# A change to a kernel

A Trainium2 kernel in raw Bass. Each change is traced through the code before it is run; then its result is given, and at the end why.

## The inputs

From the reference program:

~~~python
kernel_name = 'mk_conv_attn_hybrid_d2_conv_nchw256_r2_6672eb'
~~~

The reference program's inputs, by name, type and shape:

~~~text
x: float32 [8, 128, 32, 32]
L0_conv_Wq: float32 [64, 128]
L0_conv_bq: float32 [64]
L0_conv_Wk: float32 [64, 128]
L0_conv_bk: float32 [64]
L0_conv_Wv: float32 [64, 128]
L0_conv_bv: float32 [64]
L0_conv_Wo: float32 [128, 64]
L0_conv_bo: float32 [128]
L1_attn_W_in: float32 [584, 128]
L1_attn_conv_w: float32 [320, 4]
L1_attn_conv_b: float32 [320]
L1_attn_dt_bias: float32 [8]
L1_attn_A_log: float32 [8]
L1_attn_Dp: float32 [8]
L1_attn_gnorm_w: float32 [256]
L1_attn_norm_w: float32 [128]
L1_attn_W_out: float32 [128, 256]
L1_ffn_router_w: float32 [8, 128]
L1_ffn_w1: float32 [8, 128, 128]
L1_ffn_b1: float32 [8, 128]
L1_ffn_w2: float32 [8, 128, 128]
L1_ffn_b2: float32 [8, 128]
~~~

## The kernel

This version passes the check below. Parts that the changes do not touch are left out, as marked.

~~~python
from contextlib import ExitStack
import concourse.bass as bass
from concourse import mybir
ALU = mybir.AluOpType
ACT = mybir.ActivationFunctionType
F32 = mybir.dt.float32
F32R = mybir.dt.float32r
AX_X = mybir.AxisListType.X
AX_XY = mybir.AxisListType.XY
P = 128
BANK = 512
def hybrid_kernel(nc, x, wqk, bqk, wv, bv_rows, wo2, bo, ident, fold, group_mean,
# ... lines 13 to 15 left out
    B, C, N = x.shape
    DK = bqk.shape[0] // 2
    DV = wv.shape[1]
    NT = N // P
# ... lines 20 to 22 left out
    DI = wout.shape[1] * P
    NH = dt_bias.shape[1]
    HD = DI // NH
    DS = 32
    DCONV = conv_w.shape[2]
# ... lines 28 to 30 left out
    GN2_EPS = 1e-5
    NE = w1.shape[1]
    EXPERT_STEPS = 18
    with ExitStack() as ctx:
        def sb(name, shape, dt=F32):
            return ctx.enter_context(nc.sbuf_tensor(name, shape, dt))
# ... lines 37 to 47 stand in the diff
        neg_one = sb("neg_one", [P, NT])
        X = sb("X", [P, B, N])
        gst = sb("gst", [P, B, 2, 6])
# ... lines 51 to 59 left out
        n_w = sb("n_w", [P, 1])
        cw = sb("cw", [P, 3, DCONV])
        cb = sb("cb", [P, 3])
# ... lines 63 to 69 stand in the diff
        ones_f = sb("ones_f", [P, P])
        lhs_c = [sb(f"lhs_c{u}", [P, NT, P], F32R) for u in range(2)]
        rhs_c = [sb(f"rhs_c{u}", [P, NH, P], F32R) for u in range(2)]
        A = ExitStack()
        M = ExitStack()
        def asb(name, shape, dt=F32):
            return A.enter_context(nc.sbuf_tensor(name, shape, dt))
        def msb(name, shape, dt=F32):
            return M.enter_context(nc.sbuf_tensor(name, shape, dt))
# ... lines 79 to 92 left out
        o_n = asb("o_n", [P, NT, DV])
        w_z = asb("w_z", [P, DI + NH])
        w_x = asb("w_x", [P, 3, P])
# ... lines 96 to 101 stand in the diff
        xh = msb("xh", [P, N], F32R)
        xl = msb("xl", [P, N], F32R)
# ... lines 104 to 107 left out
        rs = msb("rs", [P, 2, NT])
# ... lines 109 to 117 stand in the diff
        dte = msb("dte", [P, NT * NH])
        dtw = msb("dtw", [P, NT * NH])
        dtl = msb("dtl", [P, NT * NH])
# ... lines 121 to 148 stand in the diff
        M.close()
# ... lines 150 to 261 left out
        m_z_ready = sem("m_z_ready")
# ... lines 263 to 265 left out
        m_silu_ready = sem("m_silu_ready")
# ... lines 267 to 271 left out
        m_x_gathered = sem("m_x_gathered")
# ... lines 273 to 286 stand in the diff
        m_out_product = sem("m_out_product")
        m_square_mean_ready = sem("m_square_mean_ready")
        m_rms_ready = sem("m_rms_ready")
# ... lines 290 to 298 stand in the diff
        a_exp_ready = sem("a_exp_ready")
        m_softplus_step = sem("m_softplus_step")
        m_factors_ready = sem("m_factors_ready")
        m_wend_ready = sem("m_wend_ready")
        attention_done = sem("attention_done")
        stat_groups = [(0, 1), (1, 2), (2, B)]
        S = [ps[:, 0:2, :], ps[:, 2:4, :]]
        T = ps[:, 4:6, :]
# ... lines 307 to 316 stand in the diff
            body(0, 0, True, False)
# ... lines 318 to 330 left out
        def _(sp):
# ... lines 332 to 351 left out
            def decay_rows(b, u, first, last):
                sp.wait_ge(m_rows_ready, b + 1)
                sp.sem_inc(wait_carrier, 1)
                if not first:
                    sp.wait_ge(m_decay_product, NT * (b - 1) + 1)
                    sp.sem_inc(wait_carrier, 1)
                for part, src in ((0, cth), (1, ctl)):
                    sp.dma_start(cum_dram[u, part], src[:].bitcast(F32)).then_inc(m_rows_written, 16)
                sp.wait_ge(m_rows_written, 32 * (b + 1))
                for part in range(2):
                    rows = cum_dram[u, part].rearrange("(c h) t -> c h t", h=NH)
                    sp.dma_start(rhs_c[u][NT * part:NT * part + NT].bitcast(F32), rows).then_inc(m_rows_read, 16)
# ... lines 364 to 370 stand in the diff
            sp.wait_ge(m_x_updated, B - 1)
            sp.sem_inc(out_free, 2)
            for dst, src in expert_loads:
                sp.dma_start(dst[:], src).then_inc(e_weights_loaded, 16)
            with sp.Fori(0, B // 2) as i:
                for u in range(2):
                    b = 2 * i + u
                    sp.wait_ge(e_out_ready, b + 1)
                    sp.dma_start(out[b], o_ch[u][:]).then_inc(out_stored, 16)
                    sp.wait_ge(out_stored, 16 * (b + 1))
# ... lines 381 to 386 stand in the diff
            for n, (b0, b1) in enumerate(stat_groups):
# ... lines 388 to 390 left out
            def heads(t):
                return t.rearrange("p (h d) -> p h d", h=NH)
            def per_head(t):
                return t.rearrange("p (h o) -> p h o", o=1).to_broadcast([t.shape[0], NH, HD])
            def norms(b, u):
# ... lines 396 to 398 left out
                pool.wait_ge(m_rstd_ready, b + 1)
# ... lines 400 to 420 stand in the diff
            root_at, norms_at = 0, 0.5
            def beside(b, u, first, last, slot):
                if slot == root_at and not first:
                    root(b - 1)
                if slot == norms_at and not last:
# ... lines 426 to 447 stand in the diff
                        start_sum(0, 0)
            def norm(b, u):
# ... lines 450 to 452 left out
                nc.gpsimd.tensor_tensor(enb[:], ers[:], emv[:, :, 0], ALU.mult).then_inc(e_shift_ready, 1)
                pool.wait_ge(e_shift_ready, 2 * b + 1)
                nc.gpsimd.tensor_tensor(enb[:], enb[:], neg_one[:], ALU.mult).then_inc(e_shift_ready, 1)
            def start_sum(b, u):
# ... lines 457 to 459 left out
                nc.gpsimd.tensor_tensor(acc[u][:].rearrange("p t c -> p (t c)"), X[:, b, :],
                                        un[:].rearrange("p t c -> p (t c)"), ALU.add).then_inc(e_sum_started, 1)
            def experts(b, u, first, last):
                if not last:
                    norm(b + 1, 1 - u)
# ... lines 465 to 470 stand in the diff
        @block.tensor
        def _(pe):
# ... lines 473 to 543 left out
            def beside(b, u, first, last, slot):
                if not first:
                    for quarter in range(4):
                        if late_pv[quarter] == slot:
                            pv(b - 1, 1 - u, 1, quarter)
                    if slot == fold_at:
                        fold_parts(b - 1)
                    if slot == out_at:
                        out_projection(b - 1)
                if not last:
                    if slot == projections_at:
                        projections(b + 1)
                    if slot == values_at:
                        values(b + 1)
                    for quarter in range(4):
                        if early_pv[quarter] == slot:
                            pv(b, u, 0, quarter)
# ... lines 561 to 579 left out
            def cols(banks, t, w):
                q = BANK // w
                return banks[:, t // q, (t % q) * w:(t % q + 1) * w]
# ... lines 583 to 625 left out
            def gates(b, u, g, h):
                if h == 0:
# ... lines 628 to 633 stand in the diff
                c = slice(g * P, (g + 1) * P)
                last = split((lo_banks, hi_banks)[g][:, h, :], (w_zh[:, c], w_zl[:, c]), (xh[:, r], xl[:, r]))
                if h == 1:
                    last.then_inc(m_z_product, 1)
            def turn_x(b, u, g):
# ... lines 639 to 645 stand in the diff
                pe.wait_ge(m_conv_ready, 3 * b + 2)
                nc.tensor.matmul(lo_banks[:, 0, 0:64], tri_f[:], dec_a[:], start=True, stop=True)
                nc.tensor.matmul(lo_banks[:, 0, 64:128], ones_f[:], dec_a[:], start=True, stop=True)
                nc.tensor.matmul(lo_banks[0:64, 1, 0:P], dec_a[:], tri_f[:], start=True,
                                 stop=True).then_inc(m_cumulated, 1)
            def turn_b(b, u):
                pe.wait_ge(m_silu_ready, 3 * b + 3)
# ... lines 653 to 666 stand in the diff
                    pe.wait_ge(m_rows_read, 64 * (b + 1))
                if not (first and c == 0):
                    pe.wait_ge(m_decay_ready, NT * b + c)
                for h in range(2):
                    done = nc.tensor.matmul(ps[:, 4 + h, :], lhs_c[u][:, c, :],
# ... lines 672 to 693 stand in the diff
            def out_product(b):
                pe.wait_ge(m_gated_ready, NT * b + NT)
                if not isinstance(b, int) or b < B - 1:
# ... lines 697 to 702 left out
            def scan(b, u, first, last):
                for c in range(NT):
                    if c == 0:
                        decay(b, u, 0, first)
                        if not first:
                            pe.wait_ge(m_gated_ready, NT * b)
                            sum_of_squares(b - 1, NT - 2)
                            sum_of_squares(b - 1, NT - 1)
# ... lines 711 to 754 stand in the diff
                        pe.wait_ge(m_x_gathered, 3 * B)
# ... lines 756 to 881 left out
        def _(act):
# ... lines 883 to 903 left out
            def beside(b, u, first, last, slot):
                if slot == o_copy_at and not first:
                    copy_o(b - 1)
                if slot == q_high_at and not last:
                    q_high(b + 1, 1 - u)
                if slot == k_high_at and not last:
                    k_high(b + 1, 1 - u)
# ... lines 911 to 931 left out
            def two(t):
                return t.rearrange("p (a n) -> p a n", a=2)
# ... lines 934 to 943 left out
            def shortcut(b, u):
                act.wait_ge(m_normed, b + 1)
                if not isinstance(b, int) or b > 1:
                    act.wait_ge(m_x_updated, b - 1)
                    act.wait_ge(m_gated_ready, NT * (b - 1))
# ... lines 949 to 952 left out
            def high(b, u):
                act.wait_ge(m_normed_turned, b + 1)
                nc.scalar.activation(two(xh[:]), by_picture(b, hi_banks), ACT.Copy).then_inc(m_xh_ready, 1)
# ... lines 956 to 962 stand in the diff
                nc.scalar.activation(dtp[:].rearrange("p t k h -> p (t k h)"), lo_banks[:, 0, 0:2 * NT * NH],
                                     ACT.Copy).then_inc(m_dt_copied, 1)
            def silus(b, u):
                for g in range(2):
                    act.wait_ge(m_z_product, 3 * b + 2 + g)
# ... lines 968 to 977 stand in the diff
                nc.scalar.activation(dte[:], dta[:], ACT.Exp, scale=-1.0).then_inc(m_softplus_step, 1)
                act.wait_ge(m_softplus_step, 2 * b + 1)
                nc.scalar.activation(dtl[:], dte[:], ACT.Ln, bias=1.0).then_inc(m_softplus_step, 1)
            def gather_x(b, u):
                for g in range(2):
                    act.wait_ge(m_x_turned, 3 * b + g + 1)
                    nc.scalar.activation(xs[u][:, :, g * P:(g + 1) * P].rearrange("p (a t) c -> p a t c", a=2),
                                         (lo_banks, hi_banks)[g].rearrange("p a (t c) -> p a t c", c=P),
# ... lines 986 to 992 stand in the diff
                                     ACT.Copy).then_inc(m_x_gathered, 1)
# ... lines 994 to 1000 stand in the diff
                    act.wait_ge(m_y_product, NT * b + c - 1)
                nc.scalar.activation(dcy[c % 2][:].rearrange("p (a h) t -> p a (h t)", a=2), ps[:, 4:6, :],
                                     ACT.Exp).then_inc(m_decay_ready, 1)
# ... lines 1004 to 1037 left out
            def token_norm(b):
# ... lines 1039 to 1042 left out
                for t in range(NT):
                    last = nc.scalar.activation(un[:, t, :], X[:, b, t * P:(t + 1) * P], ACT.Identity,
                                                bias=enb[:, t:t + 1], scale=ers[:, t:t + 1])
# ... lines 1046 to 1052 left out
            def gelu(b, n):
# ... lines 1054 to 1056 left out
                nc.scalar.activation(hid[n % 2][:], ps[:, 4 + n % 2, :], ACT.Gelu,
                                     bias=b1_f[:, n // 2:n // 2 + 1]).then_inc(e_hidden_ready, 1)
# ... lines 1059 to 1096 left out
        def _(dve):
# ... lines 1098 to 1109 left out
            def moments(n):
# ... lines 1111 to 1113 left out
                nc.vector.tensor_tensor(gE[:, b, 1], gE[:, b, 1], gmv[:, b, 1], ALU.add).then_inc(moments_ready, 1)
            def variances(n):
# ... lines 1116 to 1121 left out
                nc.vector.tensor_scalar(gvar[:, b], gvar[:, b], 0.0, GN_EPS, ALU.max, ALU.add).then_inc(var_ready, 1)
            def prepare_mamba():
                dve.wait_ge(mamba_weights_loaded, 16 * (len(loads) - 9 + 2))
                link(nc.vector.tensor_scalar(w_z[:], w_z[:], n_w[:, 0:1], None, ALU.mult))
# ... lines 1126 to 1131 stand in the diff
                    nc.vector.tensor_copy(lhs_c[u][:].rearrange("p c t -> p (c t)"), cst_f[:, 0, :])
                    done = nc.vector.tensor_copy(rhs_c[u][:].rearrange("p c t -> p (c t)"), cst_f[:, 1, :])
                link(done)
# ... lines 1135 to 1140 left out
            def normalize(b, n):
                dve.wait_ge(rstd_ready, n + 1)
                nc.vector.tensor_scalar(xn[:].rearrange("p (r c) -> p r c", r=R),
                                        X[:, b, :].rearrange("p (c r) -> p r c", r=R), gm[:, b, 0:1],
                                        grs[:, bass.ds(b, 1)], ALU.subtract, ALU.mult).then_inc(xn_ready, 1)
# ... lines 1146 to 1185 left out
            def beside(b, u, first, last, slot):
                if not first:
                    if slot == divide_at:
                        divide(b - 1, 1 - u)
                    if slot == residual_at:
                        residual(b - 1)
                if not last:
                    if slot == normalize_at:
                        normalize(b + 1, 1 if first else 2)
                    if slot == q_low_at:
                        q_low(b + 1, 1 - u)
                    if slot == k_low_at:
                        k_low(b + 1, 1 - u)
                    if slot == v_at:
                        v_parts(b + 1, 1 - u)
# ... lines 1201 to 1231 left out
            def two(t):
                return t.rearrange("p (a n) -> p a n", a=2)
            def heads(t):
                return t.rearrange("p (h d) -> p h d", h=NH)
            def per_head(t, d=HD):
                return t.rearrange("p (h o) -> p h o", o=1).to_broadcast([t.shape[0], NH, d])
            def tile(t, banks=lo_banks):
                return banks[:, t // 4, (t % 4) * P:(t % 4 + 1) * P]
            def front(b, u):
                n = [0]
                xf = dtr[:].rearrange("p c h -> p (c h)")
                df = dts[u][:].rearrange("p c h -> p (c h)")
# ... lines 1244 to 1247 left out
                def statistics():
# ... lines 1249 to 1258 left out
                    nc.vector.scalar_tensor_tensor(bve[:, 1, :], bve[:, 0, :], F32_EPS, bmv[:, :, 1],
                                                   ALU.mult, ALU.add).then_inc(m_var_ready, 1)
# ... lines 1261 to 1264 left out
                def conv(g, k):
                    rows = P if g < 2 else 2 * DS
# ... lines 1267 to 1275 stand in the diff
                        ins.then_inc(m_conv_ready, 1)
# ... lines 1277 to 1284 left out
                def softplus(half):
# ... lines 1286 to 1291 left out
                    else:
                        step(nc.vector.tensor_tensor(dtc[:], dtc[:], dti[:], ALU.mult))
                        step(nc.vector.tensor_tensor(dtl[:], dtl[:], dtc[:], ALU.add))
                        step(nc.vector.scalar_tensor_tensor(df, xf, 0.0, dtl[:], ALU.max, ALU.add))
                        nc.vector.tensor_tensor(dec_a[:].rearrange("p (c h) -> p c h", h=NH), dts[u][:],
                                                a_neg[:].rearrange("p (o h) -> p o h", o=1).to_broadcast([P, NT, NH]),
# ... lines 1298 to 1304 stand in the diff
                    step(nc.vector.tensor_copy(cth[:], ps[0:64, 1, 0:P]))
                    nc.vector.tensor_tensor(ctl[:], ps[0:64, 1, 0:P], cth[:].bitcast(F32),
                                            ALU.subtract).then_inc(m_rows_ready, 1)
                    nc.vector.tensor_tensor(ein[:, 1, :], ps[:, 0, 64:128], ein[:, 0, :],
# ... lines 1309 to 1315 stand in the diff
                    dve.wait_ge(m_inner_product, b + 1)
                    nc.vector.tensor_tensor(g_sb[u][:], hi_banks.rearrange("p a (t s) -> p (a t) s", s=P),
                                            tri_f[:].rearrange("p (o s) -> p o s", o=1).to_broadcast([P, NT, P]),
                                            ALU.mult).then_inc(m_inner_ready, 1)
# ... lines 1320 to 1325 left out
            def mixed(b, u, c):
                dve.wait_ge(m_decay_ready, NT * b + c + 1)
# ... lines 1328 to 1333 stand in the diff
                                        ALU.add).then_inc(m_square_mean_ready, 1)
            def output(b, u):
                dve.wait_ge(m_rms_ready, b + 1)
                dve.wait_ge(m_out_product, b + 1)
# ... lines 1338 to 1345 left out
            def scan(b, u, first, last):
# ... lines 1347 to 1353 left out
                for c in range(NT):
                    if c == 0:
# ... lines 1356 to 1377 stand in the diff
                    if c == 1 and not first:
                        output(b - 1, 1 - u)
                    run_at(parts, c)
                    dve.wait_ge(m_y_product, NT * b + c + 1)
                    dve.wait_ge(m_z_ready, 2 * b + 2)
# ... lines 1383 to 1390 stand in the diff
            def split_weights():
# ... lines 1392 to 1511 left out
def kernel(**inputs):
# ... lines 1513 to 1516 left out
    a = {
# ... lines 1518 to 1525 left out
        "fold": np.tile(np.eye(64, dtype=np.float32), (2, 1)),
# ... lines 1527 to 1531 left out
    rows = np.arange(32)
# ... lines 1533 to 1542 left out
    a |= {
# ... lines 1544 to 1546 left out
        "conv_w": cwt[order].reshape(3, 128, 4).transpose(1, 0, 2),
# ... lines 1548 to 1554 stand in the diff
        "ones": np.ones((128, 128), np.float32),
        "sel_rows": np.concatenate([(sel * full).astype(np.float32).reshape(32, 1024), none,
# ... lines 1557 to 1568 left out
    for name in _INS:
        v = np.ascontiguousarray(a[name])
        arrays[f"in_{name}"] = v
        args.append(nc.dram_tensor(f"in_{name}", v.shape, mybir.dt.from_np(v.dtype), kind="ExternalInput").ap())
# ... lines 1573 to 1576 left out
~~~

## The check

Each version is built for the chip and then run in the instruction-level simulator with its race detector on. The run must end, and the outputs must be finite and agree with the reference within bounds. A version can fail by a data race, a semaphore race, a deadlock, NaN or inf, wrong values, a read of memory that it has not written, or a refusal by the build. The simulator fills memory that was never written with NaN and refuses most reads of bytes that still belong to an earlier tile.

## Change 1, to the kernel above

~~~diff
--- before.py
+++ after.py
@@ -37,11 +37,7 @@
         def sem(name):
             return ctx.enter_context(nc.semaphore(name))
         ps = ctx.enter_context(nc.psum_tensor("ps", [P, 8, BANK], F32))
-        w_qk = sb("w_qk", [P, 2 * DK])
         b_qk = sb("b_qk", [P, 1])
-        w_v = sb("w_v", [P, DV])
-        b_v = sb("b_v", [P, DV])
-        w_o = sb("w_o", [P, P])
         b_o = sb("b_o", [P, 1])
         id_f = sb("id_f", [P, P])
         neg_half = sb("neg_half", [P, 2 * NT])
@@ -63,7 +59,9 @@
         w_dt = sb("w_dt", [P, 2, NH], F32R)
         dtb = sb("dtb", [P, NH])
         a_neg = sb("a_neg", [P, NH])
-        dsk = sb("dsk", [P, NH])
+        d_col = sb("d_col", [P, 2])
+        d_diag = sb("d_diag", [P, 2, P])
+        decf = sb("decf", [P, 2, DS, NT - 1])
         w_out = sb("w_out", [P, 2, P])
         g_w = sb("g_w", [P, 2])
         tri_f = sb("tri_f", [P, P])
@@ -96,6 +94,10 @@
         cst_f = asb("cst_f", [P, 2, N])
         fold_f = asb("fold_f", [P, DV])
         gmean = asb("gmean", [P, P])
+        w_qk = asb("w_qk", [P, 2 * DK])
+        w_v = asb("w_v", [P, DV])
+        b_v = asb("b_v", [P, DV])
+        w_o = asb("w_o", [P, P])
         A.close()
         xc = msb("xc", [P, N])
         xt = msb("xt", [P, NT, P])
@@ -109,9 +111,7 @@
         rp1 = msb("rp1", [P, NT])
         rnb = msb("rnb", [P, 2, NT])
         res = [msb("res0", [P, NT, P])]
-        cacc = msb("cacc", [P, 3, N])
-        xst = msb("xst", [P, 2, N])
-        b_t = msb("b_t", [DS, N])
+        cacc = [msb("cacc0", [P, 3, N])]
         dtp = msb("dtp", [P, NT, 2, NH])
         dtr = msb("dtr", [P, NT, NH])
         dta = msb("dta", [P, NT * NH])
@@ -121,28 +121,27 @@
         dtc = msb("dtc", [P, NT * NH])
         dti = msb("dti", [P, NT * NH])
         dec_a = msb("dec_a", [P, NT * NH])
-        ein = msb("ein", [P, 3, NT * NH])
+        ein = msb("ein", [P, 2, NT * NH])
+        cacc.append(msb("cacc1", [P, 3, N]))
+        c_rep = msb("c_rep", [P, N])
+        expc = msb("expc", [NT * NH, P])
         xs = [msb(f"xs{u}", [P, NT, DI]) for u in range(2)]
         zs = [msb(f"zs{u}", [P, 2, N]) for u in range(2)]
-        c_t = [msb(f"c_t{u}", [DS, N]) for u in range(2)]
+        c_dec = [msb(f"c_dec{u}", [P, NT, 2, P]) for u in range(2)]
         b_tok = [msb(f"b_tok{u}", [P, NT, DS]) for u in range(2)]
         g_sb = [msb(f"g_sb{u}", [P, NT, P]) for u in range(2)]
         res.append(msb("res1", [P, NT, P]))
         dts = [msb(f"dts{u}", [P, NT, NH]) for u in range(2)]
         wend = [msb(f"wend{u}", [P, NT, NH]) for u in range(2)]
-        eo = [msb(f"eo{u}", [P, 3, NT * NH]) for u in range(2)]
+        eo = [msb(f"eo{u}", [P, NT * NH]) for u in range(2)]
         cth = msb("cth", [NT * NH, P], F32R)
         ctl = msb("ctl", [NT * NH, P], F32R)
         dcy = [msb(f"dcy{u}", [P, NH, P]) for u in range(2)]
         mix = dcy
         xdt = [msb(f"xdt{u}", [P, DI]) for u in range(2)]
-        xw = [msb(f"xw{u}", [P, DI]) for u in range(2)]
-        xsk = [msb(f"xsk{u}", [P, DI]) for u in range(2)]
-        state = [msb(f"state{u}", [DS, DI]) for u in range(2)]
-        sdec = msb("sdec", [DS, DI])
-        yof = [msb(f"yof{u}", [P, DI]) for u in range(2)]
-        yo2 = [msb(f"yo2_{u}", [P, DI]) for u in range(2)]
-        sqt = msb("sqt", [P, 2, N])
+        xw = msb("xw", [P, NT - 1, DI])
+        state = msb("state", [P, 2, DS, NT - 1])
+        sqt = msb("sqt", [P, 4, 2, P])
         sve = msb("sve", [P, NT])
         srs = msb("srs", [P, NT])
         y_t = msb("y_t", [P, 2, N])
@@ -273,14 +272,18 @@
         m_inner_product = sem("m_inner_product")
         m_inner_ready = sem("m_inner_ready")
         m_rows_read = sem("m_rows_read")
-        m_skip_ready = sem("m_skip_ready")
+        m_row_factors_ready = sem("m_row_factors_ready")
+        m_row_factors_written = sem("m_row_factors_written")
+        m_row_factors_spread = sem("m_row_factors_spread")
+        m_c_spread = sem("m_c_spread")
+        m_decf_ready = sem("m_decf_ready")
+        m_c_decayed = sem("m_c_decayed")
         m_decay_product = sem("m_decay_product")
         m_decay_ready = sem("m_decay_ready")
         m_mix_ready = sem("m_mix_ready")
         m_xdt_ready = sem("m_xdt_ready")
         m_xw_ready = sem("m_xw_ready")
-        m_state_decayed = sem("m_state_decayed")
-        m_state_product = sem("m_state_product")
+        m_increments_product = sem("m_increments_product")
         m_state_ready = sem("m_state_ready")
         m_y_product = sem("m_y_product")
         m_square_ready = sem("m_square_ready")
@@ -290,9 +293,6 @@
         m_x_updated = sem("m_x_updated")
         m_dve_step = sem("m_dve_step")
         m_rstd_ready = sem("m_rstd_ready")
-        m_carried_product = sem("m_carried_product")
-        m_carried_ready = sem("m_carried_ready")
-        m_carried_skip_ready = sem("m_carried_skip_ready")
         m_gated_ready = sem("m_gated_ready")
         m_squares_summed = sem("m_squares_summed")
         m_dt_copied = sem("m_dt_copied")
@@ -307,10 +307,11 @@
         O = ps[:, 6:8, :]
         lo_banks, hi_banks = ps[:, 0:2, :], ps[:, 2:4, :]
         cum_dram = nc.dram_tensor("cum_dram", (2, 2, NT * NH, P), F32, kind="Internal").ap()
+        exp_dram = nc.dram_tensor("exp_dram", (2, NT * NH, P), F32, kind="Internal").ap()
         block = ctx.enter_context(nc.Block())
         loads = [(w_qk, wqk), (b_qk, bqk), (w_v, wv), (b_v, bv_rows), (w_o, wo2), (b_o, bo),
                  (id_f, ident), (fold_f, fold), (gmean, group_mean), (w_z, wz), (w_x, wx), (n_w, norm_w),
-                 (cw, conv_w), (cb, conv_b), (dtb, dt_bias), (a_neg, a_log), (dsk, d_skip), (w_out, wout),
+                 (cw, conv_w), (cb, conv_b), (dtb, dt_bias), (a_neg, a_log), (d_col, d_skip), (w_out, wout),
                  (g_w, gnorm_w), (tri_f, tri), (ones_f, ones)]
         expert_loads = [(w1_f, w1), (w2_f, w2), (b1_f, b1), (b2_f, b2_blocks), (rw_f, router), (iota, iota8)]
         def scanned(engine, body):
@@ -364,7 +365,27 @@
                     rows = cum_dram[u, part].rearrange("(c h) t -> h c t", h=NH)
                     r0 = 2 * NT + NH * part
                     sp.dma_start(lhs_c[u][r0:r0 + NH].bitcast(F32), rows).then_inc(m_rows_read, 16)
+                sp.wait_ge(m_row_factors_ready, b + 1)
+                sp.dma_start(exp_dram[u], expc[:]).then_inc(m_row_factors_written, 16)
+                sp.wait_ge(m_row_factors_written, 16 * (b + 1))
+                for h in range(4):
+                    rows = exp_dram[u].rearrange("(o k h) t -> h o k t", o=1, h=4)[h].to_broadcast([DS, 2 * NT, P])
+                    dst = c_dec[u][h * DS:(h + 1) * DS].rearrange("p c g t -> p (c g) t")
+                    sp.dma_start(dst, rows).then_inc(m_row_factors_spread, 16)
                 sp.wait_ge(m_rows_read, 64 * (b + 1))
+                sp.sem_inc(wait_carrier, 1)
+                sp.wait_ge(m_silu_ready, 3 * b + 3)
+                sp.sem_inc(wait_carrier, 1)
+                if not first:
+                    sp.wait_ge(m_c_decayed, 2 * b)
+                    sp.sem_inc(wait_carrier, 1)
+                    sp.wait_ge(m_inner_product, b)
+                    sp.sem_inc(wait_carrier, 1)
+                for h in range(4):
+                    sp.dma_start(c_rep[h * DS:(h + 1) * DS], cacc[u][DS:2 * DS, 2, :]).then_inc(m_c_spread, 16)
+                sp.wait_ge(m_row_factors_spread, 64 * (b + 1))
+                sp.sem_inc(wait_carrier, 1)
+                sp.wait_ge(m_c_spread, 64 * (b + 1))
                 sp.sem_inc(wait_carrier, 1)
             scanned(sp, decay_rows)
             sp.wait_ge(m_inner_ready, B)
@@ -381,6 +402,7 @@
                     sp.sem_inc(out_free, 1)
         @block.gpsimd
         def _(pool):
+            nc.gpsimd.memset(decf[:], 0.0)
             nc.gpsimd.memset(neg_one[:], -1.0)
             nc.gpsimd.memset(neg_half[:], -0.5).then_inc(consts_set, 1)
             pool.wait_ge(consts_set, 1)
@@ -400,21 +422,40 @@
                 nc.gpsimd.tensor_tensor(rp1[:], rs[:, 0, :], ones_f[:, 0:NT], ALU.add)
                 nc.gpsimd.tensor_tensor(rnb[:], rs[:], nmean[:].rearrange("p (o t) -> p o t", o=1).to_broadcast([P, 2, NT]),
                                         ALU.mult).then_inc(m_scales_ready, 1)
-            def operands(b, u, c, first):
-                if c >= 2 or not first:
+            def operand(b, u, c):
+                if c == 0:
+                    pool.wait_ge(m_x_gathered, 3 * b + 2)
+                if c >= 2 or not isinstance(b, int) or b > 0:
                     pool.wait_ge(m_y_product, NT * b + c - 1)
-                    pool.wait_ge(m_state_product, (NT - 1) * b + max(c - 1, 0))
-                nc.gpsimd.tensor_tensor(heads(xw[c % 2][:]), heads(xs[u][:, c, :]), per_head(wend[u][:, c, :]),
-                                        ALU.mult).then_inc(m_xw_ready, 1)
                 nc.gpsimd.tensor_tensor(heads(xdt[c % 2][:]), heads(xs[u][:, c, :]), per_head(dts[u][:, c, :]),
                                         ALU.mult).then_inc(m_xdt_ready, 1)
-                nc.gpsimd.tensor_tensor(heads(xsk[c % 2][:]), heads(xs[u][:, c, :]), per_head(dsk[:, :]),
-                                        ALU.mult).then_inc(m_skip_ready, 1)
-            def with_skip(b, c):
-                pool.wait_ge(m_skip_ready, NT * b + c + 1)
-                pool.wait_ge(m_carried_ready, (NT - 1) * b + c)
-                nc.gpsimd.tensor_tensor(yo2[c % 2][:], yof[c % 2][:], xsk[c % 2][:],
-                                        ALU.add).then_inc(m_carried_skip_ready, 1)
+            def decayed(b, u):
+                pool.wait_ge(m_row_factors_spread, 64 * (b + 1))
+                pool.sem_inc(wait_carrier, 1)
+                if not isinstance(b, int) or b > 0:
+                    pool.wait_ge(m_state_ready, b)
+                    pool.sem_inc(wait_carrier, 1)
+                for g in range(2):
+                    totals = c_dec[u][:, 1:NT - 1, g, P - 1].rearrange("p (o c) -> p o c", o=1)
+                    nc.gpsimd.tensor_copy(decf[:, g, :, 1:NT - 1],
+                                          totals.to_broadcast([P, DS, NT - 2])).then_inc(m_decf_ready, 1)
+                pool.wait_ge(m_decf_ready, 2 * b + 2)
+                pool.wait_ge(m_c_spread, 64 * (b + 1))
+                for g in range(2):
+                    rows = c_dec[u][:, 1:NT, g, :]
+                    nc.gpsimd.tensor_tensor(rows, rows, c_rep[:, P:N].rearrange("p (c t) -> p c t", t=P),
+                                            ALU.mult).then_inc(m_c_decayed, 1)
+            def weighted(b, u):
+                pool.wait_ge(m_wend_ready, b + 1)
+                pool.wait_ge(m_x_gathered, 3 * b + 2)
+                if not isinstance(b, int) or b > 0:
+                    pool.wait_ge(m_increments_product, b)
+                for c0, c1 in ((0, 4), (4, NT - 1)):
+                    nc.gpsimd.tensor_tensor(
+                        xw[:, c0:c1, :].rearrange("p c (h d) -> p (c h) d", h=NH),
+                        xs[u][:, c0:c1, :].rearrange("p c (h d) -> p (c h) d", h=NH),
+                        wend[u][:, c0:c1, :].rearrange("p c (h o) -> p (c h) o", o=1).to_broadcast([P, (c1 - c0) * NH, HD]),
+                        ALU.mult).then_inc(m_xw_ready, 1)
             def root(b):
                 pool.wait_ge(m_square_mean_ready, b + 1)
                 nc.gpsimd.tensor_tensor(srs[:], sve[:], neg_half[:, 0:NT], ALU.pow).then_inc(m_rms_ready, 1)
@@ -426,22 +467,14 @@
                     norms(b + 1, 1 - u)
             def scan(b, u, first, last):
                 for c in range(NT):
-                    if c == 0:
-                        pool.wait_ge(m_wend_ready, b + 1)
-                        pool.wait_ge(m_x_gathered, 3 * b + 2)
-                        operands(b, u, 0, first)
-                    if c < NT - 2:
-                        pool.wait_ge(m_state_ready, (NT - 1) * b + c + 1)
-                        nc.gpsimd.tensor_tensor(heads(sdec[:]), heads(state[(c + 1) % 2][:]),
-                                                per_head(eo[u][0:DS, 2, NH * (c + 1):NH * (c + 2)]),
-                                                ALU.mult).then_inc(m_state_decayed, 1)
-                    beside(b, u, first, last, c - 0.25)
-                    if c >= 1:
-                        with_skip(b, c)
                     beside(b, u, first, last, c)
                     if c + 1 < NT:
-                        operands(b, u, c + 1, first)
+                        operand(b, u, c + 1)
                     beside(b, u, first, last, c + 0.5)
+                    if c == NT - 1 and not last:
+                        decayed(b + 1, 1 - u)
+                        operand(b + 1, 1 - u, 0)
+                        weighted(b + 1, 1 - u)
                     if last and c == 1:
                         norm(0, 0)
                     if last and c == 2:
@@ -465,6 +498,9 @@
                     start_sum(b + 1, 1 - u)
             norms(0, 0)
             pool.wait_ge(x_updated, 2 * B)
+            decayed(0, 0)
+            operand(0, 0, 0)
+            weighted(0, 0)
             scanned(pool, scan)
             root(B - 1)
             scanned(pool, experts)
@@ -628,6 +664,7 @@
                     if g == 0:
                         pe.wait_ge(m_rows_ready, b + 1)
                         pe.wait_ge(m_exponent_ready, 2 * b + 2)
+                        pe.wait_ge(m_row_factors_ready, b + 1)
                     else:
                         pe.wait_ge(m_conv_ready, 3 * b + 3)
                 r = slice(h * BANK, (h + 1) * BANK)
@@ -639,7 +676,7 @@
                 pe.wait_ge(m_silu_ready, 3 * b + g + 1)
                 pe.wait_ge(m_z_ready, 2 * b + g + 1)
                 for t in range(NT):
-                    last = nc.tensor.transpose(cols((lo_banks, hi_banks)[g], t, P), xst[:, g, t * P:(t + 1) * P], id_f[:])
+                    last = nc.tensor.transpose(cols((lo_banks, hi_banks)[g], t, P), cacc[u][:, g, t * P:(t + 1) * P], id_f[:])
                 last.then_inc(m_x_turned, 1)
             def cumulate(b, u):
                 pe.wait_ge(m_dt_ready, b + 1)
@@ -653,14 +690,16 @@
                 pe.wait_ge(m_x_gathered, 3 * b + 1)
                 pe.sem_inc(wait_carrier, 1)
                 for t in range(NT):
-                    last = nc.tensor.transpose(lo_banks[:, 0, t * DS:(t + 1) * DS], b_t[:, t * P:(t + 1) * P],
+                    last = nc.tensor.transpose(lo_banks[:, 0, t * DS:(t + 1) * DS], cacc[u][0:DS, 2, t * P:(t + 1) * P],
                                                id_f[0:DS, 0:DS])
                 last.then_inc(m_x_turned, 1)
             def inner_products(b, u):
                 pe.wait_ge(m_x_gathered, 3 * b + 2)
+                pe.wait_ge(m_c_spread, 64 * (b + 1))
                 for t in range(NT):
                     r = slice(t * P, (t + 1) * P)
-                    last = nc.tensor.matmul(cols(hi_banks, t, P), b_t[:, r], c_t[u][:, r], start=True, stop=True)
+                    last = nc.tensor.matmul(cols(hi_banks, t, P), cacc[u][0:DS, 2, r], c_rep[0:DS, r],
+                                            start=True, stop=True)
                 last.then_inc(m_inner_product, 1)
             def decay(b, u, c, first=False):
                 if c == 0:
@@ -672,22 +711,45 @@
                                             rhs_c[u][:, 4 * h:4 * h + 4, :].rearrange("p h t -> p (h t)"),
                                             start=True, stop=True)
                 done.then_inc(m_decay_product, 1)
-            def state_product(b, u, c, first):
-                pe.wait_ge(m_xw_ready, NT * b + c + 1)
-                if c == 0:
-                    pe.wait_ge(m_x_gathered, 3 * b + 3)
-                    if not first:
-                        pe.wait_ge(m_carried_ready, (NT - 1) * b)
-                else:
-                    pe.wait_ge(m_state_ready, (NT - 1) * b + c)
-                    if c >= 2:
-                        pe.wait_ge(m_carried_ready, (NT - 1) * b + c - 1)
-                nc.tensor.matmul(ps[0:DS, 7, 0:DI], b_tok[u][:, c, :], xw[c % 2][:], start=True,
-                                 stop=True).then_inc(m_state_product, 1)
+            def increments(b, u):
+                pe.wait_ge(m_x_gathered, 3 * b + 3)
+                o = ps[:, 7, 0:2 * DS * (NT - 1)].rearrange("p (g d c) -> p g d c", g=2, c=NT - 1)
+                for c in range(NT - 1):
+                    if c % 4 == 0:
+                        pe.wait_ge(m_xw_ready, 2 * b + 1 + c // 4)
+                    for h in range(NH):
+                        r = slice(h % 4 * DS, h % 4 * DS + DS)
+                        last = nc.tensor.matmul(o[r, h // 4, :, c], b_tok[u][:, c, :], xw[:, c, h * HD:(h + 1) * HD],
+                                                start=True, stop=True, tile_position=(0, h % 4 * DS),
+                                                skip_group_check=True)
+                last.then_inc(m_increments_product, 1)
+            def output_rows(b, u, c):
+                o = ps[:, 6 + c % 2, 0:DI].rearrange("p (g t) -> p g t", g=2)
+                t = slice(c * P, (c + 1) * P)
+                if c == 1:
+                    pe.wait_ge(m_state_ready, b + 1)
+                    pe.wait_ge(m_c_decayed, 2 * b + 2)
+                for g in range(2):
+                    nc.tensor.matmul(o[:, g, :], d_diag[:, g, :], cacc[u][:, g, t], start=(g == 0), stop=False,
+                                     skip_group_check=True)
+                if c >= 1:
+                    for h in range(NH):
+                        r = slice(h % 4 * DS, h % 4 * DS + DS)
+                        nc.tensor.matmul(o[r, h // 4, :], state[r, h // 4, :, c - 1], c_dec[u][r, c, h // 4, :],
+                                         start=False, stop=False, tile_position=(h % 4 * DS, h % 4 * DS),
+                                         skip_group_check=True)
+                pe.wait_ge(m_mix_ready, NT * b + c + 1)
+                pe.wait_ge(m_xdt_ready, NT * b + c + 1)
+                for h in range(NH):
+                    r = slice(h % 4 * HD, h % 4 * HD + HD)
+                    last = nc.tensor.matmul(o[r, h // 4, :], xdt[c % 2][:, h * HD:(h + 1) * HD], mix[c % 2][:, h, :],
+                                            start=False, stop=True, tile_position=(0, h % 4 * HD),
+                                            skip_group_check=True)
+                last.then_inc(m_y_product, 1)
             def sum_of_squares(b, c):
                 pe.wait_ge(m_square_ready, NT * b + c + 1)
                 for g in range(2):
-                    last = nc.tensor.matmul(ps[:, 6, DI + c:DI + c + 1], sqt[:, g, c * P:(c + 1) * P], ones_f[:, 0:1],
+                    last = nc.tensor.matmul(ps[:, 6, DI + c:DI + c + 1], sqt[:, c % 4, g, :], ones_f[:, 0:1],
                                             start=(g == 0), stop=(g == 1))
                 if c == NT - 1:
                     last.then_inc(m_squares_summed, 1)
@@ -711,44 +773,21 @@
                             out_product(b - 1)
                         if not last:
                             turn_in(b + 1)
-                    if c < NT - 1:
-                        state_product(b, u, c, first)
-                    if c >= 1:
-                        pe.wait_ge(m_state_ready, (NT - 1) * b + c)
-                        if c == NT - 1:
-                            pe.wait_ge(m_carried_ready, (NT - 1) * b + c - 1)
-                        nc.tensor.matmul(ps[:, 7, DI:2 * DI], c_t[u][:, c * P:(c + 1) * P], state[c % 2][:],
-                                         start=True, stop=True).then_inc(m_carried_product, 1)
                     if not last:
                         pieces(b + 1, 1 - u, c - 0.25)
                     if c + 1 < NT:
                         decay(b, u, c + 1)
                     if not last:
                         pieces(b + 1, 1 - u, c)
-                    if c >= 1 or not first:
-                        pe.wait_ge(m_gated_ready, NT * b + c)
-                    if c == 0 and not first:
-                        pe.wait_ge(m_square_mean_ready, b)
                     if c >= 2:
+                        if c == 2 and not first:
+                            pe.wait_ge(m_square_mean_ready, b)
                         sum_of_squares(b, c - 2)
-                    pe.wait_ge(m_mix_ready, NT * b + c + 1)
-                    pe.wait_ge(m_xdt_ready, NT * b + c + 1)
-                    for g in range(2):
-                        for q in range(4):
-                            h = 4 * g + q
-                            nc.tensor.matmul(ps[q * HD:(q + 1) * HD, 6, g * P:(g + 1) * P],
-                                             xdt[c % 2][:, h * HD:(h + 1) * HD], mix[c % 2][:, h, :],
-                                             start=(g == 0), stop=False, tile_position=(0, q * HD),
-                                             skip_group_check=True)
+                    if c >= 2 or not first:
+                        pe.wait_ge(m_gated_ready, NT * b + c - 1)
+                    output_rows(b, u, c)
                     if c == 0:
-                        pe.wait_ge(m_skip_ready, NT * b + 1)
-                    else:
-                        pe.wait_ge(m_carried_skip_ready, (NT - 1) * b + c)
-                    for g in range(2):
-                        done = nc.tensor.matmul(ps[:, 6, g * P:(g + 1) * P],
-                                                (xsk[0] if c == 0 else yo2[c % 2])[:, g * P:(g + 1) * P], id_f[:],
-                                                start=False, stop=True, skip_group_check=True)
-                    done.then_inc(m_y_product, 1)
+                        increments(b, u)
                     if not last:
                         pieces(b + 1, 1 - u, c + 0.5)
                     elif c == 3:
@@ -956,7 +995,7 @@
             def tap(b, u, g):
                 banks = (hi_banks, lo_banks, hi_banks)[g]
                 act.wait_ge(m_group_product, 3 * b + g + 1)
-                nc.scalar.activation(two(cacc[:, g, :]), banks, ACT.Identity, bias=cb[:, g:g + 1],
+                nc.scalar.activation(two(cacc[u][:, g, :]), banks, ACT.Identity, bias=cb[:, g:g + 1],
                                      scale=cw[:, g, DCONV - 1:DCONV]).then_inc(m_tap_ready, 1)
             def steps(b, u):
                 act.wait_ge(m_z_product, 3 * b + 1)
@@ -968,10 +1007,9 @@
                     nc.scalar.activation(two(zs[u][:, g, :]), (lo_banks, hi_banks)[g], ACT.Silu).then_inc(m_z_ready, 1)
                 for g in range(2):
                     act.wait_ge(m_conv_ready, 3 * b + g + 1)
-                    nc.scalar.activation(xst[:, g, :], cacc[:, g, :], ACT.Silu).then_inc(m_silu_ready, 1)
+                    nc.scalar.activation(cacc[u][:, g, :], cacc[u][:, g, :], ACT.Silu).then_inc(m_silu_ready, 1)
                 act.wait_ge(m_conv_ready, 3 * b + 3)
-                nc.scalar.activation(b_t[:], cacc[0:DS, 2, :], ACT.Silu)
-                nc.scalar.activation(c_t[u][:], cacc[DS:2 * DS, 2, :], ACT.Silu).then_inc(m_silu_ready, 1)
+                nc.scalar.activation(cacc[u][0:2 * DS, 2, :], cacc[u][0:2 * DS, 2, :], ACT.Silu).then_inc(m_silu_ready, 1)
                 nc.scalar.preload_act_table_set("natural_log_exp_and_others")
             def softplus(b, u):
                 act.wait_ge(m_exponent_ready, 2 * b + 1)
@@ -986,7 +1024,10 @@
                                          ACT.Copy).then_inc(m_x_gathered, 1)
             def factors(b, u):
                 act.wait_ge(m_exponent_ready, 2 * b + 2)
-                nc.scalar.activation(eo[u][:], ein[:], ACT.Exp).then_inc(m_factors_ready, 1)
+                nc.scalar.activation(eo[u][:], ein[:, 1, :], ACT.Exp).then_inc(m_factors_ready, 1)
+                if not isinstance(b, int) or b > 0:
+                    act.wait_ge(m_row_factors_written, 16 * b)
+                nc.scalar.activation(expc[:], ps[0:NT * NH, 1, 0:P], ACT.Exp).then_inc(m_row_factors_ready, 1)
             def gather_b(b, u):
                 act.wait_ge(m_x_turned, 3 * b + 3)
                 nc.scalar.activation(b_tok[u][:].rearrange("p t s -> p (t s)"), lo_banks[:, 0, 0:NT * DS],
@@ -994,7 +1035,7 @@
             def square(b, c):
                 act.wait_ge(m_gated_ready, NT * b + c + 1)
                 r = slice(c * P, (c + 1) * P)
-                nc.scalar.activation(sqt[:, :, r], y_t[:, :, r], ACT.Square).then_inc(m_square_ready, 1)
+                nc.scalar.activation(sqt[:, c % 4], y_t[:, :, r], ACT.Square).then_inc(m_square_ready, 1)
             def decays(b, c, first):
                 act.wait_ge(m_decay_product, NT * b + c + 1)
                 if c >= 2 or not first:
@@ -1126,6 +1167,7 @@
                 link(nc.vector.tensor_scalar(w_x[:], w_x[:], n_w[:, 0:1], None, ALU.mult))
                 for g in range(2):
                     nc.vector.tensor_scalar(w_out[:, g, :], w_out[:, g, :], g_w[:, g:g + 1], None, ALU.mult)
+                    nc.vector.tensor_scalar(d_diag[:, g, :], id_f[:], d_col[:, g:g + 1], None, ALU.mult)
                 nc.vector.tensor_copy(w_zh[:], w_z[:])
                 nc.vector.tensor_copy(w_xh[:], w_x[:])
                 for u in range(2):
@@ -1267,9 +1309,9 @@
                     banks = (hi_banks, lo_banks, hi_banks)[g][0:rows].rearrange("p a n -> p (a n)")
                     if k == 1:
                         dve.wait_ge(m_tap_ready, 3 * b + g + 1)
-                    ins = nc.vector.scalar_tensor_tensor(cacc[0:rows, g, k:N], banks[:, 0:N - k],
+                    ins = nc.vector.scalar_tensor_tensor(cacc[u][0:rows, g, k:N], banks[:, 0:N - k],
                                                          cw[0:rows, g, DCONV - 1 - k:DCONV - k],
-                                                         cacc[0:rows, g, k:N], ALU.mult, ALU.add)
+                                                         cacc[u][0:rows, g, k:N], ALU.mult, ALU.add)
                     if k < DCONV - 1:
                         step(ins)
                     else:
@@ -1298,7 +1340,6 @@
                                                 ALU.mult).then_inc(m_dt_ready, 1)
                 def exponents():
                     dve.wait_ge(m_cumulated, b + 1)
-                    nc.vector.tensor_copy(ein[:, 2, :], ps[:, 0, 64:128])
                     if not isinstance(b, int) or b > 0:
                         dve.wait_ge(m_rows_read, 64 * b)
                     nc.vector.tensor_copy(ein[:, 0, :], ps[:, 0, 0:64])
@@ -1309,7 +1350,7 @@
                                             ALU.subtract).then_inc(m_exponent_ready, 1)
                 def ends():
                     dve.wait_ge(m_factors_ready, b + 1)
-                    nc.vector.tensor_tensor(wend[u][:].rearrange("p c h -> p (c h)"), eo[u][:, 1, :], df,
+                    nc.vector.tensor_tensor(wend[u][:].rearrange("p c h -> p (c h)"), eo[u][:], df,
                                             ALU.mult).then_inc(m_wend_ready, 1)
                 def inner():
                     assert n[0] == DVE_FRONT_STEPS, n
@@ -1328,6 +1369,13 @@
                 nc.vector.scalar_tensor_tensor(mix[c % 2][:], dcy[c % 2][:], 1.0,
                                                g_sb[u][:, c:c + 1, :].to_broadcast([P, NH, P]),
                                                ALU.min, ALU.mult).then_inc(m_mix_ready, 1)
+            def states(b):
+                dve.wait_ge(m_increments_product, b + 1)
+                dve.wait_ge(m_decf_ready, 2 * b + 2)
+                nc.vector.tensor_tensor_scan(state[:].rearrange("p g d c -> p (g d c)"),
+                                             decf[:].rearrange("p g d c -> p (g d c)"),
+                                             ps[:, 7, 0:2 * DS * (NT - 1)], 0.0, ALU.mult,
+                                             ALU.add).then_inc(m_state_ready, 1)
             def mean_square(b):
                 dve.wait_ge(m_squares_summed, b + 1)
                 nc.vector.tensor_scalar(sve[:], ps[:, 6, DI:DI + NT], 1.0 / DI, GN2_EPS, ALU.mult,
@@ -1356,22 +1404,6 @@
                         mixed(b, u, 0)
                         if not first:
                             mean_square(b - 1)
-                    if c < NT - 1:
-                        dve.wait_ge(m_state_product, (NT - 1) * b + c + 1)
-                        if c >= 1 or not first:
-                            dve.wait_ge(m_carried_product, (NT - 1) * b + c)
-                        if c == 0:
-                            nc.vector.tensor_copy(state[1][:], ps[0:DS, 7, 0:DI]).then_inc(m_state_ready, 1)
-                        else:
-                            dve.wait_ge(m_state_decayed, (NT - 2) * b + c)
-                            nc.vector.tensor_tensor(state[(c + 1) % 2][:], ps[0:DS, 7, 0:DI], sdec[:],
-                                                    ALU.add).then_inc(m_state_ready, 1)
-                    if c >= 1:
-                        dve.wait_ge(m_carried_product, (NT - 1) * b + c)
-                        if c >= 3 or not first:
-                            dve.wait_ge(m_carried_skip_ready, (NT - 1) * b + c - 2)
-                        nc.vector.tensor_tensor(heads(yof[c % 2][:]), heads(ps[:, 7, DI:2 * DI]),
-                                                per_head(eo[u][:, 0, NH * c:NH * c + NH]), ALU.mult).then_inc(m_carried_ready, 1)
                     run_at(parts, c - 0.25)
                     if c < NT - 1:
                         mixed(b, u, c + 1)
@@ -1383,8 +1415,10 @@
                     if c == 0 and not first:
                         dve.wait_ge(m_out_product, b)
                     r = slice(c * P, (c + 1) * P)
-                    nc.vector.tensor_tensor(y_t[:, :, r], ps[:, 6, 0:DI].rearrange("p (g t) -> p g t", g=2),
+                    nc.vector.tensor_tensor(y_t[:, :, r], ps[:, 6 + c % 2, 0:DI].rearrange("p (g t) -> p g t", g=2),
                                             zs[u][:, :, r], ALU.mult).then_inc(m_gated_ready, 1)
+                    if c == 0:
+                        states(b)
                     if c == 1 and last:
                         dve.wait_ge(m_x_updated, b)
                     run_at(parts, c + 0.5)
@@ -1548,7 +1582,7 @@
         "conv_b": cbs[order].reshape(3, 128).T,
         "dt_bias": np.broadcast_to(g["L1_attn_dt_bias"], (128, 8)),
         "a_log": np.broadcast_to(g["L1_attn_A_log"], (128, 8)),
-        "d_skip": np.broadcast_to(g["L1_attn_Dp"], (128, 8)),
+        "d_skip": np.repeat(g["L1_attn_Dp"], 32).reshape(2, 128).T,
         "wout": g["L1_attn_W_out"].T.reshape(2, 128, 128).transpose(1, 0, 2),
         "gnorm_w": g["L1_attn_gnorm_w"].reshape(2, 128).T,
         "tri": np.triu(np.ones((128, 128), np.float32)),
~~~

### Trace

1. Hunks in order.
   - w_qk, w_v, b_v and w_o move to the A stack, which shares space with M. dsk becomes d_col, d_diag and decf.
   - cacc becomes a pair. xst, b_t and c_t go; c_rep, expc and c_dec[2] come. eo, xw, state and sqt are reshaped; xsk, sdec, yof and yo2 go.
   - Semaphores for skip, carried and state decay go; those for row factors, C spread, decf and increments come. exp_dram is new.
   - SP gains the exp_dram write, the spread into c_dec and the copy into c_rep.
   - Pool gains the decf memset, `operand`, `decayed` and `weighted`.
   - PE: gates gain a wait; `increments` (bank 7) and `output_rows` (bank 6 + c%2) are new; gated and mean waits move.
   - ACT: in-place silu, expc, sqt slots c%4. DVE: d_diag, `states` as a scan, gating from bank 6 + c%2. Host: d_skip layout.

2. Sizes used below: NT = 8, DI = 256, NH = 8, HD = DS = 32, N = 1024. Growth: cacc1 12 KiB, c_dec 16, c_rep 4, xw about 5 net, small tiles about 4. Removed: xst 8, b_t 4, c_t 8, sqt 4, the row tiles about 9. The net is a few KiB, and the full total cannot be formed because many allocations are left out.

3. SP chain. Is c_dec[u] written before its readers? expc is `Exp` of ps[0:64, 1, 0:P], row c*8+head. The view `"(o k h) t -> h o k t"` with h=4 gives k = 2c+g, which matches `(c g)`. Picture 0: exp_dram write reaches 16, four spreads reach 64, then c_rep reaches 64. Pool waits on both 64s before multiplying. Overwriting c_rep waits for `m_c_decayed, 2 * b` and `m_inner_product, b`, its two reading engines. expc reuse waits `m_row_factors_written, 16 * b`. These orders hold.

4. decf. Is column 0 ever unwritten? The memset of the whole tile precedes `consts_set`, which Pool waits on; later copies fill columns 1 to 6 only. The scan therefore multiplies by 0 at each (g, d) row start, and columns 1..6 take exp(total) of chunks 1..6. state[..., c-1] is used for chunk c, so the recurrence is right. Pool's next decf write waits `m_state_ready, b`.

5. Bank 1 read by ACT in `factors`. Could it meet DVE's read of the same bank? `m_exponent_ready` 2b+2 comes after the ctl subtraction on DVE's FIFO, and gates then wait `m_row_factors_ready, b + 1` before PE overwrites. Closed. Where ACT calls `factors` relative to `silus` is on lines left out, so a cycle there cannot be judged.

6. Bank 7. increments(b) comes after output_rows(b, 0) and writes columns 0..447. The previous picture's c=7 gating also read bank 7, but PE waits `m_gated_ready, NT * b` at c=0. output_rows at c=1 waits `m_state_ready, b + 1`, so the scan has read the bank first. Bank 7 is sound.

7. Bank 6, start of a picture. Is DVE's `mean_square(b - 1)`, which reads ps[:, 6, 256:264], finished before output_rows(b, 0) writes bank 6? The removed lines held `if c == 0 and not first: pe.wait_ge(m_square_mean_ready, b)`. The new wait sits under `if c == 2 and not first`. At c=0 PE issues sum_of_squares(b-1, 7), which releases DVE, then possibly out_product, then decay(1), which waits only for decays(0), then waits for gated 8b-1, and then the d_diag matmuls with start=True. No printed wait names m_square_mean_ready before them. Columns differ (0..255 against 256..263), but the Trainium skill's PSUM page says a TensorE write and a VectorE read collide per bank and quadrant, not per address.

8. Bank 6 inside a picture. In trip c, `sum_of_squares(b, c - 2)` now precedes the gated wait, and that wait fell from NT*b+c to NT*b+c-1. Take the last picture, where pieces are not run, at c=3. PE has issued output_rows(2) into bank 6. DVE, on m_y_product 8b+3, reads ps[:, 6, 0:256] for gating c=2. PE goes on: decay(4) needs m_decay_ready 8b+4, and sum_of_squares(1) needs m_square_ready 8b+2, that is gating of c=1. It then writes ps[:, 6, 257].

9. Could another engine close step 8? The candidate is ACT doing square(2) before decays(3), which decay(4) needs. DVE's trip 2 runs `mixed(b, u, 3)` before gating c=2, and mixed(3) waits for decays(3). square(2) waits for gating c=2. Were square(2) ahead of decays(3) on ACT, all three would lock, so decays(3) must come first and implies nothing about gating c=2. The last picture has no `pieces` waits on PE either. The following `m_gated_ready, 8b+2` covers c=1 only, and comes after the write. Nothing orders gating c=2 with the matmul at c=3; the same holds at c=5 and c=7.

10. Did the former code treat such sharing as something to order? The removed state_product waited for m_carried_ready c-1, although carried data lay in columns DI to 2*DI and the state in 0 to DI of bank 7. Those waits served the bank alone, and bank 6 had equivalents in the two waits now moved.

11. Other places, briefly. cacc[u] is rewritten by tap(b+2) only after PE's group product, which follows output_rows(b) in PE's in-order matmuls. xw reuse waits m_increments_product. sqt slot c%4: reuse by square(c) needs sum(c-4) done, and gating c follows output_rows(c), which comes after sum(c-2) on PE. xdt and dcy reuse goes through m_y_product. Each closes.

12. Weighing. The arithmetic and DMA chains hold. Two accesses to bank 6 lost their ordering: DVE's mean_square read against output_rows(b, 0), and gating of an even c against sum_of_squares at the next odd c. The second is unordered by printed lines in the last picture. The forecast is a PSUM bank conflict reported as a race; the remaining doubt is the left-out ACT order and space total.

Verdict before the run: it fails with a data race (chance of passing: 17 in 100).

### Result

The version failed with a data race.

~~~text
PsumBankConflict: PSUM bank conflict (core 0): PE WRITE(ps) and the earlier DVE READ(ps) both use PSUM bank 6, partitions 0-31, and nothing orders them: the earlier instruction is DVE instruction #330 and engine PE is only synchronized with DVE instructions through #329.
Prior Instruction I-6073 : DVE TensorTensor wait:S[m_z_ready]>=2 out=[dt.float32@y_t_set+256:[[2048, 128], [1024, 2], [1, 128]]] in=[dt.float32@ps_set+3072:[[4096, 128], [1, 256]], dt.float32@zs0_set+256:[[2048, 128], [1024, 2], [1, 128]]] op=AluOpType.mult  update:S[m_gated_ready]++1
Current Instruction I-1737 :  PE Matmult wait:S[m_square_ready]>=2 out=[dt.float32@ps_set+3329:[[4096, 128], [1, 1]]] in=[dt.float32@ones_f_set:[[128, 128], [1, 1]], dt.float32@sqt_set+256:[[1024, 128], [1, 128]]] start_tensor_calc=True stop_tensor_calc=False tile_size=(128, 128) tile_position=(0, 0) 
~~~

## Trying a fix

Step 8 found it: column 3329 is bank 6, column 257, so PE's matmul is `sum_of_squares(0, 1)` in trip 3, and DVE #330 gates chunk 2. Odd trips need `m_gated_ready` at NT*b+c before that sum. Step 7's lost `m_square_mean_ready` wait is restored too.

~~~diff
--- before.py
+++ after.py
@@ -780,11 +780,14 @@
                     if not last:
                         pieces(b + 1, 1 - u, c)
-                    if c >= 2:
-                        if c == 2 and not first:
-                            pe.wait_ge(m_square_mean_ready, b)
-                        sum_of_squares(b, c - 2)
+                    if c == 0 and not first:
+                        pe.wait_ge(m_square_mean_ready, b)
                     if c >= 2 or not first:
                         pe.wait_ge(m_gated_ready, NT * b + c - 1)
+                    if c >= 2 and c % 2 == 0:
+                        sum_of_squares(b, c - 2)
                     output_rows(b, u, c)
+                    if c >= 3 and c % 2 == 1:
+                        pe.wait_ge(m_gated_ready, NT * b + c)
+                        sum_of_squares(b, c - 2)
                     if c == 0:
                         increments(b, u)
~~~

Odd trips fill bank 7 first, then wait for gating of chunk c-1 before the sum touches bank 6; even trips already need gating of c-2. `mean_square` now precedes `output_rows(b, 0)`. The awaited DVE work needs only earlier PE work among printed lines, and each sqt slot is still summed before reuse. Left-out lines and a fault that the first one hid, in later pictures or the scan's values, remain the risk. Chance of passing: 70 in 100.

The patched version failed with a data race.

~~~text
RaceCondition: Single-core race (core 0)
WRITE(uh0) without proper synchronization with prior op READ(cacc1) which is PE instruction #3662, but this WRITE is only synchronized with PE instructions through #3657.
Prior Instruction I-3082 :  PE Matmult out=[dt.float32@ps_set+3072:[[4096, 128], [1, 128]]] in=[dt.float32@cacc1_set+512:[[3072, 128], [1, 128]], dt.float32@d_diag_set:[[256, 128], [1, 128]]] start_tensor_calc=True stop_tensor_calc=False tile_size=(128, 128) tile_position=(0, 0) 
Current Instruction I-4992 : ACT Activation wait:S[e_turned]>=1 out=[dt.float32r@uh0_set:[[1024, 128], [1, 1024]]] in=[dt.float32@ps_set:[[4096, 128], [1, 1024]], 0, 1, 0] func=ActivationFunctionType.Copy  update:S[e_high_ready]++1
~~~

### A second try, on top of the first

The first fault is gone; one it hid now shows. ACT writes `uh0`, on `e_turned` 1, over bytes of `cacc1` that PE #3662 reads. That matmul reads `cacc1` column 512, group 0, chunk 4: the first of `output_rows` at c=4. ACT is ordered only through PE #3657. `uh0` is an expert tile, likely laid over M tiles dead in the last picture, and expert work starts inside that picture's scan. The change placed `cacc1` among those tiles, yet `output_rows` now reads it through chunk 7. A dead tile there would be a repair. `c_dec0` serves: the last picture has u=1, its own rows are in `c_dec1`, and PE's last read of `c_dec0` precedes this scan. So `c_dec0` and `cacc1` exchange places.

~~~diff
--- before.py
+++ after.py
@@ -123,10 +123,11 @@
         dec_a = msb("dec_a", [P, NT * NH])
         ein = msb("ein", [P, 2, NT * NH])
-        cacc.append(msb("cacc1", [P, 3, N]))
+        c_dec = [msb("c_dec0", [P, NT, 2, P])]
         c_rep = msb("c_rep", [P, N])
         expc = msb("expc", [NT * NH, P])
         xs = [msb(f"xs{u}", [P, NT, DI]) for u in range(2)]
         zs = [msb(f"zs{u}", [P, 2, N]) for u in range(2)]
-        c_dec = [msb(f"c_dec{u}", [P, NT, 2, P]) for u in range(2)]
+        c_dec.append(msb("c_dec1", [P, NT, 2, P]))
+        cacc.append(msb("cacc1", [P, 3, N]))
         b_tok = [msb(f"b_tok{u}", [P, NT, DS]) for u in range(2)]
         g_sb = [msb(f"g_sb{u}", [P, NT, P]) for u in range(2)]
~~~

The M total is unchanged. A 16 KiB tile replaces one of 12 KiB, so the tiles between move up by 4 KiB and those after `cacc1` stay. `uh0` then meets only `c_dec0`, whose readers PE and Pool have passed it before the expert turn. The risk is the left-out expert layout: another early tile may reach `cacc1` or an xs1 neighbour, or a fault in values may follow. Chance of passing: 74 in 100.

The patched version passed the check.

The pass confirms both cures together; the `m_square_mean_ready` move was not run alone, and nothing ran on a chip. Odd trips give up running later PE work past gating c-1. Try 2 guessed at the left-out expert layout; "meets only `c_dec0`" is unproven. "A 16 KiB tile" is false: `[P, NT, 2, P]` takes 8 KiB per partition, so the tiles between moved down by 4 KiB, nearer to `uh0`. Nor did the two tiles exchange places exactly: `cacc1` now stands behind `c_dec1`.

## Why change 1 failed

For PSUM the deciding rule, from the Trainium skill's PSUM page and the first message, is ordering per bank and quadrant, not per column. Before the change, the wait for `m_gated_ready, NT * b + c` stood ahead of every later write to bank 6 in trip c.

That page says an overlap raises an error and mostly corrupts the read, so the values on a chip would be at risk whenever the two meet; not run.

For shared SBUF bytes the rule is that a compute instruction, such as this ACT write, may overwrite them only after their last reader and their last writer have finished, with that order known to its engine. Before the change, the last picture's scan read no `cacc`: the skip term came from `xs` through `xsk`, and `cacc` was finished with once the silus had run.

The trace in hindsight. Steps 8 and 9 decided it, with decays(3) shown to imply nothing about gating c = 2. Step 10 is false in part: it says that the removed waits served the bank alone. The `m_carried_ready` wait in `state_product` also kept the carried product that followed it from overwriting columns DI to 2*DI before DVE had read them; at c = 7, where no state product ran, the carried product held that wait itself. The verdict does not rest on that sentence.

Step 8 argued only for the last picture; the message's waits put the pair in picture 0, so the left-out `pieces` gave no protection there either. The build settles the space doubt of step 2, and reaching this matmul settles the feared ACT cycle of step 5 for the first front.

Step 7's fault, `mean_square` against `output_rows(b, 0)`, was not run by itself; the patched version lacks it, since its `m_square_mean_ready` wait is back at c == 0. Step 11 followed `cacc[u]` only to its rewrite by tap(b+2) and missed the expert tile `uh0`, which shared bytes with `cacc1`, so its "Each closes" is false for `cacc1`. That second race showed only after the first was mended.

To carry over. When an output is double-buffered over two PSUM banks and its reader wait is relaxed by one trip, check every other matmul that still writes one of those banks, even in other columns, against the newest read that the relaxed wait no longer covers. When a change makes a tile live longer, check also which later tiles share its bytes.
